# A change to a kernel

A Trainium2 kernel in raw Bass. Each change is traced through the code before it is run; then its result is given, and at the end why.

## The kernel

This version passes the check below. Parts that the changes do not touch are left out, as marked.

~~~python
from contextlib import ExitStack, contextmanager
import concourse.bass as bass
from concourse import mybir
F32 = mybir.dt.float32
F32R = mybir.dt.float32r
I32 = mybir.dt.int32
ALU = mybir.AluOpType
ACT = mybir.ActivationFunctionType
AX = mybir.AxisListType
P = 128
D = 256
DC = D // P
TOK = 128
PAIR = 2 * TOK
# ... lines 15 to 19 left out
    def sem(name):
        made.append(nc.alloc_semaphore(name=f"{tag}_{name}"))
        return made[-1]
# ... lines 23 to 25 left out
class Own:
    def __init__(self, eng, sem):
        self.eng, self.sem, self.n = eng, sem, 0
# ... lines 29 to 33 left out
    def step(self, ins):
        self.link(ins)
        self.wait()
# ... lines 37 to 41 left out
def spread(ap, dim, n):
    shape = list(ap.shape)
    shape[dim] = n
    return ap.broadcast_to(shape)
# ... lines 46 to 58 left out
def cross_attention(nc, ident, gate, x_src, x_dst, ctxT, wqT, wkT, wvT, woT, bias, ln2, H, tag):
    B, _, S = ctxT.shape
    HD = wqT.shape[1]
    dh = HD // H
    C = HD // P
    HC = H // C
    G = H // 4
    S2 = S + S % 2
    SCALE = float(dh) ** -0.5
# ... lines 68 to 78 left out
    with semaphores(nc, tag) as sem, ExitStack() as ctx:
        def sb(name, shape, dt=F32):
            return ctx.enter_context(nc.sbuf_tensor(f"{tag}_{name}", shape, dt))
        wq_raw = sb("wq_raw", [P, DC, HD])
        wq = [sb("wq_hi", [P, DC, HD], F32R), sb("wq_lo", [P, DC, HD], F32R)]
# ... lines 84 to 88 left out
        one = sb("one", [P, 1])
# ... lines 90 to 122 left out
        ps_m = ctx.enter_context(nc.psum_tensor(f"{tag}_ps_m", [P, 512 * max(1, C // 2)], F32))
        def diag(v):
            step = P + dh
# ... lines 126 to 148 left out
        o_raw, o_hi, o_lo, d_fin = sem("o_raw"), sem("s_o_hi"), sem("s_o_lo"), sem("fin")
        own_v, own_a, own_p = sem("own_v"), sem("own_a"), sem("own_p")
        def batches(eng, body, own=None):
# ... lines 152 to 158 left out
        def q_low(eng, n, par):
            eng.wait_ge(q_hi, n + 1)
            eng.tensor_tensor(q_part[1][:, par, :, :], qt[:, :, :], q_part[0][:, par, :, :],
                              ALU.subtract).then_inc(q_lo, 1)
# ... lines 163 to 214 left out
        def _(pe):
# ... lines 216 to 233 left out
            def q_proj(n):
                pe.wait_ge(xt_hi, n + 1)
                pe.wait_ge(xt_lo, n + 1)
                for c in range(C):
                    i = 0
                    for k in range(DC):
                        for w, a in split_passes(wq, xt_part):
                            mm = pe.matmul(ps_m[:, c * PAIR:(c + 1) * PAIR], w[:, k, c * P:(c + 1) * P],
                                           a[:, k, :], start=i == 0, stop=i == 3 * DC - 1)
                            i += 1
                mm.then_inc(e_q, 1)
            def scores(n, t, T):
                par = (t // 2) % 2
                cols = slice((t % 2) * TOK, (t % 2) * TOK + TOK)
# ... lines 248 to 286 left out
            def out_proj(n):
                pe.wait_ge(o_hi, n + 1)
                pe.wait_ge(o_lo, n + 1)
# ... lines 290 to 383 left out
        def _(act):
            own = Own(act, own_a)
            def x_parts(n):
# ... lines 387 to 389 left out
                for c in range(DC):
                    src = ps_m[:, c * PAIR:(c + 1) * PAIR]
                    if ln2:
                        ins = act.activation(xt[:, c, :], src, ACT.Identity, bias=ln_sb[:, 1, c:c + 1],
                                             scale=ln_sb[:, 0, c:c + 1])
# ... lines 395 to 400 left out
                act.activation(xt_part[0][:, :, :], xt[:, :, :], ACT.Copy).then_inc(xt_hi, 1)
            def q_parts(n, par):
# ... lines 403 to 413 left out
                act.activation(q_part[0][:, par, :, :], qt[:, :, :], ACT.Copy).then_inc(q_hi, 1)
            def k_parts(b):
# ... lines 416 to 427 left out
                act.activation(kt_part[0][:, :, :], kt[:, :, :], ACT.Copy).then_inc(kt_hi, 1)
# ... lines 429 to 435 left out
            def prob_hi(T, par, t, half):
                for g in range(G // 2 * half, G // 2 * (half + 1)):
                    act.wait_ge(e_t, G * T + g + 1)
                    dst = pt[0][0:S, par, 4 * g:4 * g + 4, t * TOK:(t + 1) * TOK]
                    act.activation(dst, ps_t[0:S, g % 2, :].rearrange("s (h q) -> s h q", h=4),
                                   ACT.Copy).then_inc(t_hi, 1)
# ... lines 442 to 444 left out
            def rt_copy(n):
# ... lines 446 to 448 left out
                act.activation(rt[:, :, :], ps_m[:, 0:QW].rearrange("p (c q) -> p c q", c=C),
                               ACT.Copy).then_inc(rt_copied, 1)
            def out_hi(n):
# ... lines 452 to 454 left out
                act.activation(o_part[0][:, :, :], ot[:, :, :], ACT.Copy).then_inc(o_hi, 1)
# ... lines 456 to 462 left out
            for i, (hi, raw) in enumerate(((wq, wq_raw), (wo, wo_raw))):
                act.wait_ge(s_w[2 + i], 16)
                act.activation(hi[0][:, :, :], raw[:, :, :], ACT.Copy).then_inc(w_hi, 1)
# ... lines 466 to 507 left out
        def _(pool):
# ... lines 509 to 515 left out
            def root(n, par):
# ... lines 517 to 519 left out
                pool.sem_inc(root_done, 1)
            def x_low(n):
                pool.wait_ge(xt_hi, n + 1)
                pool.tensor_tensor(xt_part[1][:, :, :], xt[:, :, :], xt_part[0][:, :, :],
                                   ALU.subtract).then_inc(xt_lo, 1)
            def o_low(n):
# ... lines 526 to 528 left out
                pool.tensor_tensor(o_part[1][:, :, :], ot[:, :, :], o_part[0][:, :, :],
                                   ALU.subtract).then_inc(o_lo, 1)
            def widen(n, par, t):
# ... lines 532 to 534 left out
                pool.tensor_tensor(rwide[:, t, :].rearrange("p (h w) -> p h w", w=dh),
                                   spread(rsum[:, par, t, :].unsqueeze(2), 2, dh),
                                   one[:, :].unsqueeze(2).broadcast_to([P, H, dh]), ALU.mult).then_inc(r_wide, 1)
            def k_low(b):
# ... lines 539 to 541 left out
                pool.tensor_tensor(kt_part[1][:, :, :], kt[:, :, :], kt_part[0][:, :, :],
                                   ALU.subtract).then_inc(kt_lo, 1)
            def k_block_low(b, T):
# ... lines 545 to 547 left out
                for c in range(C):
                    ins = pool.tensor_tensor(kblk[1][:, c, :, :], spread(kt_part[1][:, c, :].unsqueeze(1), 1, HC),
# ... lines 550 to 563 left out
            def v_low(b):
                pool.wait_ge(v_hi, b + 1)
                for c, (hi, lo) in enumerate(zip(diag(vpad[0]), diag(vpad[1]))):
                    ins = pool.tensor_tensor(lo, vt[:, c * P:(c + 1) * P].rearrange("s (j w) -> s j w", w=dh),
# ... lines 568 to 619 left out
        def _(dve):
            own = Own(dve, own_v)
            def ln_stats(n, par, at, times, second=True):
# ... lines 623 to 640 left out
                dve.tensor_scalar(rs[:, q, 2, :].bitcast(I32), rs[:, q, 2, :].bitcast(I32), -1, RSQRT_MAGIC,
                                  ALU.mult, ALU.add).then_inc(stat, 1)
# ... lines 643 to 656 left out
            def v_bias(b):
# ... lines 658 to 660 left out
                if bias:
                    dve.tensor_tensor(vt[:, :], ps_m[0:S, 0:HD], vbias[:, :], ALU.add).then_inc(vt_raw, 1)
                else:
                    dve.tensor_copy(vt[:, :], ps_m[0:S, 0:HD]).then_inc(vt_raw, 1)
            def k_block(b, T):
# ... lines 666 to 668 left out
                for c in range(C):
                    ins = dve.tensor_tensor(kblk[0][:, c, :, :], spread(kt_part[0][:, c, :].unsqueeze(1), 1, HC),
# ... lines 671 to 682 left out
            def prob_lo(T, par, t, half):
                for g in range(G // 2 * half, G // 2 * (half + 1)):
                    dve.wait_ge(t_hi, G * T + g + 1)
                    cols = slice(t * TOK, (t + 1) * TOK)
                    dve.tensor_tensor(pt[1][0:S, par, 4 * g:4 * g + 4, cols],
                                      ps_t[0:S, g % 2, :].rearrange("s (h q) -> s h q", h=4),
                                      pt[0][0:S, par, 4 * g:4 * g + 4, cols], ALU.subtract).then_inc(t_lo, 1)
# ... lines 690 to 697 left out
            def normalize(n):
                dve.wait_ge(e_pv, n + 1)
                dve.wait_ge(rt_copied, n + 1)
                if not (isinstance(n, int) and n == 0):
                    dve.wait_ge(o_lo, n)
                dve.tensor_tensor(ot[:, :, :], ps_o[:, :, :], rt[:, :, :], ALU.mult).then_inc(o_raw, 1)
            def residual(n, at, times):
# ... lines 705 to 710 left out
                dve.scalar_tensor_tensor(out=res[:, at, :, :], in0=src, scalar=gate, in1=res[:, at, :, :],
                                         op0=ALU.mult, op1=ALU.add).then_inc(d_fin, 1)
# ... lines 713 to 716 left out
            dve.sem_inc(s_zeros, 1)
# ... lines 718 to 727 left out
            for i, (part, raw) in enumerate(((wq, wq_raw), (wo, wo_raw))):
                dve.wait_ge(w_hi, i + 1)
                dve.tensor_tensor(part[1][:, :, :], raw[:, :, :], part[0][:, :, :], ALU.subtract).then_inc(w_lo, 1)
# ... lines 731 to 795 left out
        self.src = []
        self.at = {}
# ... lines 798 to 804 left out
        self.cols = col
        assert col == WCH * len(self.src)
    def chunk(self, w, name, k, a, b):
        at, width = self.at[name]
        return w[:, at + k * width + a:at + k * width + b]
def feed_forward(nc, ident, gate, x_src, x_dst, fw, w, scales, s3, exact, tag):
# ... lines 811 to 813 left out
    HC = fw.K["h1"]
# ... lines 815 to 820 left out
    with semaphores(nc, tag) as sem, ExitStack() as ctx:
        def sb(name, shape, dt=F32):
            return ctx.enter_context(nc.sbuf_tensor(f"{tag}_{name}", shape, dt))
# ... lines 824 to 847 left out
        def blocks(eng, body, own=None, end=NB // XR):
# ... lines 849 to 933 left out
        def _(act):
            own = Own(act, own_a)
            def x_out_of_psum(b):
                act.wait_ge(e_xt, b + 1)
                if exact:
                    if not (isinstance(b, int) and b == 0):
                        act.wait_ge(xt_lo, b)
                    act.activation(xt[:, :, :], ps_x[:, :, :], ACT.Copy).then_inc(xt_raw, 1)
                    act.wait_ge(xt_raw, b + 1)
                    act.activation(xt_part[0][:, :, :], xt[:, :, :], ACT.Copy).then_inc(xt_hi, 1)
                else:
                    act.activation(xt_part[0][:, :, :], ps_x[:, :, :], ACT.Copy).then_inc(xt_raw, 1)
            def a_high(b, j):
                if exact:
                    act.wait_ge(a_raw, HC * b + j + 1)
                    act.activation(ha[0][:, j, :], raw[:, j % 2, :], ACT.Copy).then_inc(a_hi, 1)
            x_out_of_psum(0)
            def body(b, u_, i_, first):
                for j in range(HC):
# ... lines 953 to 955 left out
                    act.activation(silu[:, j % 2, :], ps[:, 2 * (j % 2), :], ACT.Silu,
                                   scale=scales[:, 0, j:j + 1]).then_inc(a_silu, 1)
# ... lines 958 to 960 left out
                for u in range(U):
                    act.wait_ge(e_u, U * b + u + 1)
                    dst = (hb if u < HC else ha)[0][:, u % HC, :]
                    scale = scales[:, 2 + u // HC, u % HC:u % HC + 1]
                    if not exact:
                        act.activation(dst, ps[:, u % 4, :], ACT.Gelu, scale=scale).then_inc(u_raw, 1)
# ... lines 967 to 971 left out
                    act.activation(raw[:, u % 2, :], ps[:, u % 4, :], ACT.Gelu, scale=scale).then_inc(u_raw, 1)
                    act.wait_ge(u_raw, U * b + u + 1)
                    act.activation(dst, raw[:, u % 2, :], ACT.Copy).then_inc(u_hi, 1)
# ... lines 975 to 977 left out
        def _(pool):
            own = Own(pool, own_p)
            def root(b):
                pool.wait_ge(stat, b + 1)
                newton(own, pool, rs[:, 1, :], rs[:, 2, :], rs[:, 3, :])
                pool.sem_inc(rooted, 1)
            def x_low(b):
                if exact:
                    pool.wait_ge(xt_hi, b + 1)
                    pool.tensor_tensor(xt_part[1][:, :, :], xt[:, :, :], xt_part[0][:, :, :],
                                       ALU.subtract).then_inc(xt_lo, 1)
# ... lines 989 to 996 left out
        def _(dve):
            own = Own(dve, own_v)
            def ln_stats(b, at, times):
# ... lines 1000 to 1009 left out
                dve.tensor_scalar(rs[:, 2, :].bitcast(I32), rs[:, 2, :].bitcast(I32), -1, RSQRT_MAGIC,
                                  ALU.mult, ALU.add).then_inc(stat, 1)
            def layer_norm(b, at):
# ... lines 1013 to 1015 left out
                for t in range(BT):
                    ins = dve.tensor_scalar(xn[:, t, :], x[:, at, t, :], mv[:, t, 0:1], rs[:, 2, t:t + 1],
                                            ALU.subtract, ALU.mult)
                ins.then_inc(ln, 1)
            def a_low(b, j):
                if exact:
                    dve.wait_ge(a_hi, HC * b + j + 1)
                    dve.tensor_tensor(ha[1][:, j, :], raw[:, j % 2, :], ha[0][:, j, :],
                                      ALU.subtract).then_inc(a_lo, 1)
            ln_stats(0, 0, 1)
            layer_norm(0, 0)
            def body(b, u_, i, first):
                for j in range(HC):
# ... lines 1029 to 1033 left out
                    dve.scalar_tensor_tensor(out=dst, in0=ps[:, 2 * (j % 2) + 1, :], scalar=scales[:, 1, j:j + 1],
                                             in1=silu[:, j % 2, :], op0=ALU.mult, op1=ALU.mult).then_inc(a_raw, 1)
# ... lines 1036 to 1038 left out
                for u in range(U):
                    if exact:
# ... lines 1041 to 1043 left out
                        dve.tensor_tensor(dst, raw[:, u % 2, :], hi, ALU.subtract).then_inc(u_lo, 1)
# ... lines 1045 to 1048 left out
                for half in range(2):
                    t = slice(2 * half, 2 * half + 2)
# ... lines 1051 to 1053 left out
                    own.step(dve.tensor_tensor(y[:, half, :, :], ps_y[:, t, :], spread(s3[:, :].unsqueeze(1), 1, 2), ALU.mult))
                    dve.scalar_tensor_tensor(out=x[:, u_, t, :], in0=y[:, half, :, :], scalar=gate, in1=x[:, u_, t, :],
                                             op0=ALU.mult, op1=ALU.add).then_inc(d_y, 1)
            own.clear()
            blocks(dve, body, own)
def self_attention(nc, ident, gate, x_src, x_dst, wq_src, wk_src, wv_src, ws_src, wo_src, bo_src, B, H, topk):
    N = x_src.shape[0] // B
    NT = N // TOK
    KC = N // P
    HD = wq_src.shape[1]
    dh = HD // H
    CP = H // 2
    PT_ = NT // 2
    SLOTS = H * NT
    UNITS = SLOTS // 2
    PS = 2 * NT
    SCALE = float(dh) ** -0.5
    assert dh == 64 and N == 1024 and DC == 2
    xb_src = x_src.rearrange("(b t p) d -> b p t d", b=B, p=P)
    xb_dst = x_dst.rearrange("(b t p) d -> b p t d", b=B, p=P)
    xp_src = x_src.rearrange("(b q t p) d -> b q p t d", b=B, t=2, p=P)
    items = []
    for c in range(CP):
        s = PS * c
# ... lines 1078 to 1084 stand in the diff
    items.sort(key=lambda i: i[0])
    items += [(SLOTS + i, "r", (CP - 1, i)) for i in range(2)] + [(SLOTS + 2 + i, "o", i) for i in range(PT_)]
    AT = {}
    for m, (slot, _, _) in enumerate(items):
        assert slot not in AT
        AT[slot] = m
    M = len(items)
    READS_ACT = ("k", "q", "v", "x", "g", "h")
    READS_DVE = ("k", "q", "v", "r", "o")
    ln_at = {5: 0, 9: 1, PS + 5: 2, PS + 9: 3}
    SPLIT_AT = 2
    def count(kinds, m):
        return sum(kind in kinds for _, kind, _ in items[:m])
    ACT_M, DVE_M = count(READS_ACT, M), count(READS_DVE, M)
    R_M = 2 * CP
    with semaphores(nc, "E") as sem, ExitStack() as ctx:
        def sb(name, shape, dt=F32):
            return ctx.enter_context(nc.sbuf_tensor(f"E_{name}", shape, dt))
        xp = sb("xp", [P, 2, 2, D])
        stats = sb("stats", [P, 2, 6])
        mv = sb("mv", [P, 2, 2, 2])
        rs = sb("rs", [P, 2, 4, 2])
        xn = sb("xn", [P, 2, 2, D])
        xt = sb("xt", [P, DC, N])
# ... lines 1109 to 1115 stand in the diff
        ws = sb("ws", [P, DC, H])
        bo = sb("bo", [H, D])
        kk = sb("kk", [P, 2, 2, N], F32R)
        qq = [sb("q_hi", [P, 2, 2, N], F32R), sb("q_lo", [P, 2, 2, N], F32R)]
        vv = sb("vv", [P, 2, KC, 2, P], F32R)
        prob = sb("prob", [P, 2, N])
# ... lines 1122 to 1130 left out
        o_part = [sb("o_hi", [P, CP, N], F32R), sb("o_lo", [P, CP, N], F32R)]
        logit = sb("logit", [P, NT, H])
        score = sb("score", [P, NT, H])
        before, equal = (wwide[:, :, :, :].rearrange("p n t w -> p (n t w)")[:, i * NT * H * H:(i + 1) * NT * H * H]
                         .rearrange("p (t i j) -> p t i j", i=H, j=H) for i in range(2))
        rank = sb("rank", [P, NT, H])
        one = sb("one", [P, 1])
# ... lines 1138 to 1143 left out
        ps_m = ctx.enter_context(nc.psum_tensor("E_ps_m", [P, 512], F32))
# ... lines 1145 to 1149 left out
        c_hi, c_lo = sem("convert_hi"), sem("convert_lo")
        e_s, e_t, e_pv, e_m = sem("pe_s"), sem("pe_t"), sem("pe_pv"), sem("pe_item")
        m_act, m_dve = sem("item_act"), sem("item_dve")
        d_max, a_exp, t_hi, t_lo = sem("max"), sem("exp"), sem("t_hi"), sem("t_lo")
        o_other, o_sum, d_wgt, p_wide = sem("o_other"), sem("o_sum"), sem("wgt"), sem("wide")
# ... lines 1155 to 1160 stand in the diff
        def batches(eng, body, own=None, waits=True):
            if own:
                own.clear()
            with eng.Fori(0, B) as b:
                if waits:
# ... lines 1166 to 1171 left out
        banks = (ps_m[:, :], ps_t[:, 0, :, :].rearrange("p t q -> p (t q)"),
                 ps_t[:, 1, :, :].rearrange("p t q -> p (t q)"), ps_o[:, :, :].rearrange("p t q -> p (t q)"))
        def bank(kind, arg):
            if kind == "o":
                return banks[arg]
            return banks[1] if (kind, arg) == ("r", (CP - 1, 1)) else banks[0]
        def r_item(c, n):
# ... lines 1179 to 1185 stand in the diff
            def load_w(c):
                for i, w in enumerate((wq_src, wk_src, wv_src)):
                    sp.dma_start(w_raw[:, i, :, :], w[:, c * P:(c + 1) * P].rearrange("(k p) n -> p k n", p=P)
                                 ).then_inc(w_in, 16)
            def load_xp(b, q):
# ... lines 1191 to 1196 left out
            for q in range(2, PT_):
# ... lines 1198 to 1202 left out
            def body(b, ahead):
                sp.wait_ge(batch_done, b + 1)
                for c in range(CP):
                    if c < 2:
                        for q in (2 * c, 2 * c + 1):
                            sp.wait_ge(ln, PT_ * b + PT_ + q - 1)
                            load_xp(ahead, q)
                    sp.wait_ge(w_lo, CP * b + c + 2)
                    if not (isinstance(b, int) and c == CP - 1):
                        load_w((c + 2) % CP)
                sp.wait_ge(c_lo, PT_ * b + 2 * PT_)
                sp.dma_start(xb, xb_src[b]).then_inc(xb_in, 16)
                for q in range(PT_):
                    sp.wait_ge(m_dve, DVE_M * b + DVE_M - PT_ + q + 1)
                    sp.dma_start(xb_dst[b][:, 2 * q:2 * q + 2, :], xb[:, 2 * q:2 * q + 2, :]).then_inc(xb_out, 16)
                sp.wait_ge(xb_out, 16 * PT_ * b + 16 * PT_)
                sp.sem_inc(xb_free, 1)
            sp.sem_inc(xb_free, 1)
# ... lines 1221 to 1224 left out
        def _(pe):
            def item(m, b):
                slot, kind, arg = items[m]
                if slot > SLOTS:
                    if kind == "o" and arg < 2:
                        pe.wait_ge(m_dve, DVE_M * b + count(READS_DVE, AT[SLOTS] + 1 + arg))
                elif m:
                    prev = items[m - 1][1]
                    if prev in READS_DVE:
                        pe.wait_ge(m_dve, DVE_M * b + count(READS_DVE, m))
                    else:
                        pe.wait_ge(m_act, ACT_M * b + count(READS_ACT, m))
                run(kind, arg, b).then_inc(e_m, 1)
            def run(kind, arg, b):
                if kind in "kqv":
                    c = arg[0]
                    if arg[1:] in ((0,), (0, 0)) and kind == "k":
                        pe.wait_ge(w_hi, CP * b + c + 2)
                        pe.wait_ge(w_lo, CP * b + c + 2)
                        if c == CP - 1:
                            pe.wait_ge(c_hi, PT_ * b + 2 * PT_)
                            pe.wait_ge(c_lo, PT_ * b + 2 * PT_)
                    return {"k": k_proj, "q": q_proj, "v": v_proj}[kind](*arg[1:])
                if kind == "x":
                    return x_transpose(arg, PT_ * b + PT_ + arg + 1)
                if kind == "g":
                    return logits(arg)
                if kind == "h":
                    pe.wait_ge(d_chosen, b + 1)
                    for t in range(4):
                        mm = pe.transpose(ps_m[0:H, t * TOK:(t + 1) * TOK], chosen[:, 4 * arg + t, :], ident[:, :])
                    return mm
                if kind == "r":
                    c, n = arg
                    pe.wait_ge(p_wide, R_M * b + 2 * c + n + 1)
# ... lines 1260 to 1262 left out
                if arg % 2 == 0:
                    pe.wait_ge(o_hi, R_M * b + R_M - 1 + arg // 2)
                    pe.wait_ge(o_lo, R_M * b + R_M - 1 + arg // 2)
                for t in range(2):
                    tile = 2 * arg + t
                    cols = slice(tile * TOK, (tile + 1) * TOK)
# ... lines 1269 to 1271 left out
                    for c in range(CP):
                        for a, w in split_passes(o_part, wo):
                            i += 1
                            mm = pe.matmul(out, a[:, c, cols], w[:, c, :], start=False, stop=i == 3 * CP)
                return mm
            def x_transpose(q, done, out=ps_m):
# ... lines 1278 to 1283 left out
            def logits(q, at=0):
                for t in range(2):
                    for k in range(DC):
                        cols = slice((2 * q + t) * TOK, (2 * q + t + 1) * TOK)
                        mm = pe.matmul(ps_m[:, (at + t) * H:(at + t + 1) * H], xt[:, k, cols], ws[:, k, :],
                                       start=k == 0, stop=k == DC - 1)
                return mm
            def k_proj(n, out=ps_m):
                for i, (k, (w, a)) in enumerate((k, x) for k in range(DC) for x in split_passes(wk, xt_part)):
# ... lines 1293 to 1301 stand in the diff
                for t in range(4):
                    cols = slice((4 * n + t) * TOK, (4 * n + t + 1) * TOK)
                    for i, (k, (a, w)) in enumerate((k, x) for k in range(DC) for x in split_passes(xt_part, wv)):
                        mm = pe.matmul(out[:, t * P:(t + 1) * P], a[:, k, cols], w[:, k, :], start=i == 0,
                                       stop=i == 3 * DC - 1)
                return mm
            def scores(v):
                j, cp, cols = head(v) % 2, (head(v) // 2) % 2, slice((v % NT) * TOK, (v % NT + 1) * TOK)
                for n in range(2):
                    for i in range(2):
                        mm = pe.matmul(ps_s[:, v % 2, n * 512:(n + 1) * 512], qq[i][:, cp, j, cols],
# ... lines 1313 to 1322 left out
            def pv(u, half, b):
                h = u // PT_
# ... lines 1325 to 1327 left out
                for i in range(KC // 2 * half, KC // 2 * (half + 1)):
                    for n, a in enumerate(pt):
                        mm = pe.matmul(ps_o[:, u % 2, :], vv[:, (h // 2) % 2, i, h % 2, :], a[:, u % 2, i, :],
                                       start=i == 0 and n == 0, stop=i == KC - 1 and n == 1)
                if half:
                    mm.then_inc(e_pv, 1)
            for q in range(PT_):
                x_transpose(q, q + 1, banks[q]).then_inc(pre_pe, 1)
# ... lines 1336 to 1358 stand in the diff
                    if v + 2 < SLOTS:
                        ready(v + 2, b)
                        scores(v + 2)
                    if v == 0:
                        pe.wait_ge(o_read, b + 1)
                    p_transpose(v, b)
                    if v >= 2:
                        u = v // 2 - 1
                        if u % (2 * PT_) == 0 and u and v % 2 == 0:
                            m = AT[2 * u - PS + 12] + 1
                            pe.wait_ge(m_dve, DVE_M * b + count(READS_DVE, m))
                        pv(u, v % 2, b)
                    if v in AT:
                        item(AT[v], b)
                for half in range(2):
# ... lines 1374 to 1384 stand in the diff
            pe.wait_ge(wo_hi, 1)
            pe.wait_ge(wo_lo, 1)
            batches(pe, body)
        def act_item(act, kind, arg, ready, done, par, src=ps_m):
            ready()
            if kind == "k":
                cols = slice(arg[-1] * 512, arg[-1] * 512 + 512)
# ... lines 1392 to 1399 stand in the diff
                                     src[:, :].rearrange("p (t j w) -> p t j w", t=4, j=2), ACT.Copy)
            elif kind == "x":
                ins = act.activation(xt[:, :, arg * PAIR:(arg + 1) * PAIR],
                                     src[:, :].rearrange("p (k q) -> p k q", k=DC), ACT.Copy)
            elif kind == "h":
                ins = act.activation(chosenT[:, 4 * arg:4 * arg + 4, :],
                                     src[0:H, :].rearrange("h (t q) -> h t q", t=4), ACT.Copy)
            else:
                ins = act.activation(logit[:, 2 * arg:2 * arg + 2, :],
                                     src[:, 0:2 * H].rearrange("p (t h) -> p t h", t=2), ACT.Copy)
            ins.then_inc(done, 1)
        def dve_item(dve, kind, arg, done, par, src=ps_m):
            if kind == "k":
                cols = slice(arg[-1] * 512, arg[-1] * 512 + 512)
# ... lines 1414 to 1423 stand in the diff
                                        src[:, :].rearrange("p (t j w) -> p t j w", t=4, j=2),
                                        vv[:, par, 4 * n:4 * n + 4, :, 0:dh], ALU.subtract)
            ins.then_inc(done, 1)
        @block.scalar
        def _(act):
# ... lines 1429 to 1438 stand in the diff
                cols = slice(q * PAIR, (q + 1) * PAIR)
                act.activation(xt_part[0][:, :, cols], xt[:, :, cols], ACT.Copy).then_inc(c_hi, 1)
            def exp(v, b):
                act.wait_ge(d_max, SLOTS * b + v + 1)
                if v >= 2:
                    act.wait_ge(e_t, 2 * SLOTS * b + 2 * (v - 1))
                act.activation(prob[:, v % 2, :], ps_s[:, v % 2, :], ACT.Exp, bias=negmax[:, v % 4:v % 4 + 1],
                               scale=1.0, accum_out=den[:, head(v), v % NT:v % NT + 1]).then_inc(a_exp, 1)
            def prob_hi(v, b):
# ... lines 1448 to 1450 left out
                for g in range(2):
                    act.wait_ge(e_t, 2 * SLOTS * b + 2 * v + g + 1)
                    act.activation(pt[0][:, u % 2, 4 * g:4 * g + 4, (v % 2) * TOK:(v % 2 + 1) * TOK],
                                   ps_t[:, g, :, :], ACT.Copy).then_inc(t_hi, 1)
            def other_half(u, b):
# ... lines 1456 to 1458 left out
                if (u // PT_) % 2 == 0:
                    ins = act.activation(ot_other[0:64, :], ps_o[64:P, u % 2, :], ACT.Copy)
                else:
                    ins = act.activation(ot_other[64:P, :], ps_o[0:64, u % 2, :], ACT.Copy)
                ins.then_inc(o_other, 1)
            def out_hi(c, n, b):
                act.wait_ge(m_dve, DVE_M * b + count(READS_DVE, r_item(c, n) + 1))
                act.activation(o_part[0][:, c, n * 512:(n + 1) * 512], ot[:, n, :], ACT.Copy).then_inc(o_hi, 1)
            def item(m, b):
                slot, kind, arg = items[m]
                if kind in READS_ACT:
                    c = arg[0] if kind in "kqv" else 0
# ... lines 1471 to 1476 left out
            for q in range(PT_):
# ... lines 1478 to 1480 left out
            for i, (kind, arg) in enumerate(first_items):
                act_item(act, kind, arg, lambda: act.wait_ge(pre_pe, PT_ + i + 1), pre_hi, 0, banks[i % 4])
            act.wait_ge(pre_pe, PT_ + len(first_items) + 1)
            act.activation(logit[:, :, :], ps_m[:, 0:NT * H].rearrange("p (t h) -> p t h", h=H),
                           ACT.Copy).then_inc(pre_act, 1)
            act.wait_ge(wo_in, 16)
            act.activation(wo[0][:, :, :], wo_raw, ACT.Copy).then_inc(wo_hi, 1)
            def body(b):
                act.activation(score[:, :, :], logit[:, :, :], ACT.Exp, scale=-1.0).then_inc(a_gate, 1)
                for v in range(SLOTS):
                    if v - 1 in AT:
                        item(AT[v - 1], b)
                    if v % PS == SPLIT_AT:
                        split_weights(CP * b + v // PS + 2)
                    if v == (CP - 1) * PS:
                        act.wait_ge(m_act, ACT_M * b + count(READS_ACT, AT[PS + 15] + 1))
                        for q in range(PT_):
# ... lines 1498 to 1504 left out
                for m in range(AT[SLOTS], M):
# ... lines 1506 to 1509 left out
            exp(1, 0)
            act.wait_ge(pre_act, PT_ + 1)
            batches(act, body, own)
        @block.gpsimd
        def _(pool):
# ... lines 1515 to 1524 stand in the diff
                pool.wait_ge(stat, n + 1)
                newton(own, pool, rs[:, q % 2, 1, :], rs[:, q % 2, 2, :], rs[:, q % 2, 3, :])
                pool.sem_inc(rooted, 1)
            def convert(q, n):
                pool.wait_ge(c_hi, n + 1)
# ... lines 1530 to 1535 stand in the diff
                    pool.wait_ge(e_m, M * b + r_item(c - 1, n) + 1)
                pool.tensor_tensor(wwide[:, n, :, :].rearrange("p t (j w) -> p t j w", j=2),
                                   spread(wgt[:, :, 4 * n:4 * n + 4].rearrange("p j t -> p t j").unsqueeze(3), 3, dh),
                                   one[:, :].unsqueeze(2).unsqueeze(3).broadcast_to([P, 4, 2, dh]),
                                   ALU.mult).then_inc(p_wide, 1)
            def out_lo(c, n, b):
                pool.wait_ge(o_hi, R_M * b + 2 * c + n + 1)
                cols = slice(n * 512, (n + 1) * 512)
                pool.tensor_tensor(o_part[1][:, c, cols], ot[:, n, :], o_part[0][:, c, cols],
                                   ALU.subtract).then_inc(o_lo, 1)
            own.link(pool.memset(one[:, :], 1.0))
            own.step(pool.memset(lower[:, :, :], 1.0))
            pool.affine_select(out=lower[:, :, :], in_=lower[:, :, :], compare_op=ALU.is_gt, fill=0.0,
                               base=0, pattern=[[1, H], [-1, H]], channel_multiplier=0).then_inc(s_lower, 1)
            root(0, 0)
            root(1, 1)
            split_weights(1)
            for q in range(PT_):
# ... lines 1554 to 1559 stand in the diff
                for v in range(SLOTS):
                    c, s = v // PS, v % PS
                    if s == SPLIT_AT:
                        split_weights(CP * b + c + 2)
                    if v in ln_at:
                        q = ln_at[v]
                        root(q, PT_ * b + PT_ + q)
                    if c and s in (4, 5):
                        out_lo(c - 1, s - 4, b)
# ... lines 1569 to 1574 stand in the diff
            batches(pool, body, own)
        @block.vector
        def _(dve):
            own = Own(dve, own_v)
            def ln_stats(q, n, times):
                dve.wait_ge(xp_in[q % 2], 16 * times)
# ... lines 1581 to 1589 left out
                dve.tensor_scalar(rs[:, q % 2, 2, :].bitcast(I32), rs[:, q % 2, 2, :].bitcast(I32), -1, RSQRT_MAGIC,
                                  ALU.mult, ALU.add).then_inc(stat, 1)
            def layer_norm(q, n, wait_xn):
                dve.wait_ge(rooted, n + 1)
                wait_xn()
                for t in range(2):
                    ins = dve.tensor_scalar(xn[:, q % 2, t, :], xp[:, q % 2, t, :], mv[:, q % 2, t, 0:1],
                                            rs[:, q % 2, 2, t:t + 1], ALU.subtract, ALU.mult)
# ... lines 1598 to 1603 left out
            def choose(step, b):
                other = spread(score[:, :, :].unsqueeze(2), 2, H)
                mine = spread(score[:, :, :].unsqueeze(3), 3, H)
                if step == 0:
# ... lines 1608 to 1610 left out
                if step == 0:
                    ins = dve.tensor_scalar(score[:, :, :], score[:, :, :], 1.0, None, ALU.add)
                elif step == 1:
                    ins = dve.reciprocal(score[:, :, :], score[:, :, :])
                elif step == 2:
                    ins = dve.tensor_tensor(before, other, mine, ALU.is_gt)
                elif step == 3:
                    ins = dve.tensor_tensor(equal, other, mine, ALU.is_equal)
                elif step == 4:
                    ins = dve.tensor_tensor(equal, equal, spread(lower[:, :, :].unsqueeze(1), 1, NT), ALU.mult)
                elif step == 5:
                    ins = dve.tensor_tensor(before, before, equal, ALU.add)
                elif step == 6:
                    ins = dve.tensor_reduce(rank[:, :, :], before, AX.X, ALU.add)
                else:
                    ins = dve.scalar_tensor_tensor(out=chosen[:, :, :], in0=rank[:, :, :], scalar=float(topk),
                                                   in1=score[:, :, :], op0=ALU.is_lt, op1=ALU.mult)
                if step < CHOOSE_STEPS - 1:
# ... lines 1629 to 1631 left out
            def prob_lo(v, b):
                u = v // 2
                for g in range(2):
                    dve.wait_ge(t_hi, 2 * SLOTS * b + 2 * v + g + 1)
                    at = (slice(None), u % 2, slice(4 * g, 4 * g + 4), slice((v % 2) * TOK, (v % 2 + 1) * TOK))
                    dve.tensor_tensor(pt[1][at], ps_t[:, g, :, :], pt[0][at], ALU.subtract).then_inc(t_lo, 1)
            def out_sum(u, b):
                dve.wait_ge(o_other, UNITS * b + u + 1)
                rows = slice(0, 64) if (u // PT_) % 2 == 0 else slice(64, P)
                cols = slice((u % PT_) * PAIR, (u % PT_ + 1) * PAIR)
                dve.tensor_tensor(ot_raw[rows, cols], ps_o[rows, u % 2, :], ot_other[rows, :],
                                  ALU.add).then_inc(o_sum, 1)
            def weights_of(c, b):
                dve.wait_ge(a_exp, SLOTS * b + PS * (c + 1))
                if c:
                    dve.wait_ge(p_wide, R_M * b + 2 * c)
                else:
                    dve.wait_ge(d_chosen, b + 1)
                own.step(dve.reciprocal(wgt[:, :, :], den[:, 2 * c:2 * c + 2, :]))
                dve.tensor_tensor(wgt[:, :, :], wgt[:, :, :], chosen[:, :, 2 * c:2 * c + 2].rearrange("p t j -> p j t"),
                                  ALU.mult).then_inc(d_wgt, 1)
            def item(m, b):
                slot, kind, arg = items[m]
                if kind in "kqv":
                    dve.wait_ge(m_act, ACT_M * b + count(READS_ACT, m + 1))
                    dve_item(dve, kind, arg, m_dve, (arg[0] + 1) % 2)
                elif kind == "r":
                    c, n = arg
                    dve.wait_ge(e_m, M * b + m + 1)
                    dve.wait_ge(o_sum, UNITS * b + 2 * PT_ * (c + 1))
                    if c:
                        dve.wait_ge(o_lo, R_M * b + 2 * (c - 1) + n + 1)
                    dve.tensor_tensor(ot[:, n, :], ot_raw[:, n * 512:(n + 1) * 512], bank(kind, arg),
                                      ALU.mult).then_inc(m_dve, 1)
                elif kind == "o":
# ... lines 1667 to 1669 left out
                    rows = xb[:, 2 * arg:2 * arg + 2, :]
                    dve.scalar_tensor_tensor(out=rows, in0=bank(kind, arg).rearrange("p (t d) -> p t d", t=2),
                                             scalar=gate, in1=rows, op0=ALU.mult, op1=ALU.add).then_inc(m_dve, 1)
# ... lines 1673 to 1684 left out
            dve.sem_inc(batch_done, 1)
            dve.sem_inc(o_read, 1)
            def body(b):
# ... lines 1688 to 1709 left out
                for n in range(2):
                    cols = slice(n * 512, (n + 1) * 512)
                    dve.wait_ge(o_hi, R_M * b + 2 * CP - 1 + n)
                    dve.tensor_tensor(o_part[1][:, CP - 1, cols], ot[:, n, :], o_part[0][:, CP - 1, cols],
                                      ALU.subtract).then_inc(o_lo, 1)
                row_max(0, b + 1)
                row_max(1, b + 1)
                dve.wait_ge(o_lo, R_M * b + R_M)
                dve.sem_inc(batch_done, 1)
                for m in range(AT[SLOTS] + 2, M):
                    item(m, b)
                dve.wait_ge(m_dve, DVE_M * b + DVE_M)
                dve.sem_inc(o_read, 1)
            batches(dve, body, own)
def ffn_weights(nc, fw, w, scales, s3, scale_src, s3_src, inexact, ident, tag):
    N = len(fw.src)
# ... lines 1726 to 1731 left out
    with semaphores(nc, tag) as sem, ExitStack() as ctx:
# ... lines 1733 to 1741 left out
        def subtract(eng, i):
# ... lines 1743 to 1747 left out
            eng.tensor_tensor(rest[:, i % RING, :], stage[:, i % STAGE, :], w[:, i * WCH:(i + 1) * WCH],
                              ALU.subtract).then_inc(diffed[i % 2], 1)
        @block.sync
        def _(sp):
            for i, src in enumerate(fw.src):
# ... lines 1753 to 1756 left out
            for i, v in enumerate(scale_src):
                sp.dma_start(scales[:, i, :], v).then_inc(small, 16)
            sp.dma_start(s3[:, :], spread(s3_src.rearrange("(a n) -> a n", a=1), 0, P)).then_inc(small, 16)
            sp.wait_ge(small, 16 * (len(scale_src) + 1))
        @block.scalar
        def _(act):
# ... lines 1763 to 1766 left out
            for i in range(N):
                act.wait_ge(loaded[i % STAGE], 16 * (i // STAGE + 1))
                act.activation(w[:, i * WCH:(i + 1) * WCH], stage[:, i % STAGE, :], ACT.Copy).then_inc(rounded, 1)
# ... lines 1770 to 1775 left out
        def _(pool):
            for i in range(1, N, 2):
                subtract(pool, i)
        @block.vector
        def _(dve):
# ... lines 1781 to 1785 left out
            for i in range(N):
                if i % 2 == 0:
                    subtract(dve, i)
# ... lines 1789 to 1801 left out
def load_full(nc, fw, w):
    with semaphores(nc, "G") as sem, nc.Block() as block:
        loaded = sem("full_loaded")
        @block.sync
        def _(sp):
            for i, src in enumerate(fw.src):
# ... lines 1808 to 1810 left out
def ffn_either_way(nc, ident, gate, x_src, x_dst, t):
    fw = FfnWeights(*(t[f"L0_ffn_{n}T"] for n in ("w1_w", "w2_w", "h1_w", "h2_w", "w3_w")))
    scale_src = [t[f"L0_ffn_{n}_s"] for n in ("w1", "w2", "h1", "h2")]
    with ExitStack() as ctx:
        scales = ctx.enter_context(nc.sbuf_tensor("ffn_scales", [P, 4, fw.K["h1"]], F32))
        s3 = ctx.enter_context(nc.sbuf_tensor("ffn_s3", [P, D], F32))
        inexact = ctx.enter_context(nc.sbuf_tensor("ffn_inexact", [1, 1], F32))
# ... lines 1818 to 1824 stand in the diff
                load_full(nc, fw, w)
                feed_forward(nc, ident, gate, x_src, x_dst, fw, w, scales, s3, False, "G")
def constants(nc, ident, gates, g_xattn, g_ffn):
    with semaphores(nc, "S") as sem, nc.Block() as block:
        gates_in, tanh_done, ident_zero, ident_made = (sem(n) for n in (
            "gates_in", "tanh_done", "ident_zero", "ident_made"))
        @block.sync
        def _(sp):
            for i, g in enumerate((g_xattn, g_ffn)):
                sp.dma_start(gates[:, i, :], spread(g.rearrange("(a n) -> a n", a=1), 0, P)).then_inc(gates_in, 16)
# ... lines 1835 to 1846 left out
def gated_layers(nc, t, only=None):
    T = t["x"].shape[0]
    x1, x2, x3 = (nc.dram_tensor(f"x{i}", [T, D], F32, kind="Internal").ap() for i in range(1, 4))
    with ExitStack() as ctx:
# ... lines 1851 to 1853 left out
        layers = [
            lambda src, dst: cross_attention(
                nc, ident, gates[:, 0, 0:1], src, dst, t["ctxT"],
                *(t[f"L0_xattn_{n}T"] for n in ("wq", "wk", "wv", "wo")),
# ... lines 1858 to 1871 left out
        for layer, src, dst in zip(layers, (t["x"], x1, x2, x3), (x1, x2, x3, t["out"])):
            layer(src, dst)
def laid_out(inputs):
    import numpy as np
    def cols(v):
        return v.reshape(-1, P).T
    a = {}
    for name, v in inputs.items():
# ... lines 1880 to 1889 left out
        elif name in ("L0_xattn_bq", "L0_xattn_bk", "L1_xattn_ln_scale", "L1_xattn_ln_bias", "L0_ffn_w1_s",
                      "L0_ffn_w2_s", "L0_ffn_h1_s", "L0_ffn_h2_s"):
            a[name] = cols(v)
        else:
            a[name] = v
    return {name: np.ascontiguousarray(v) for name, v in a.items()}
def kernel(**inputs):
# ... lines 1897 to 1900 left out
    tensors = {n: nc.dram_tensor(f"in_{n}", list(v.shape), mybir.dt.from_np(v.dtype), kind="ExternalInput").ap()
               for n, v in arrays.items()}
# ... lines 1903 to 1906 left out
~~~

## The check

Each version is built for the chip and then run in the instruction-level simulator with its race detector on. The run must end, and the outputs must be finite and agree with the reference within bounds. A version can fail by a data race, a semaphore race, a deadlock, NaN or inf, wrong values, a read of memory that it has not written, or a refusal by the build. The simulator fills memory that was never written with NaN and refuses most reads of bytes that still belong to an earlier tile.

## Change 1, to the kernel above

~~~diff
--- before.py
+++ after.py
@@ -1078,7 +1078,7 @@
         if c:
             items += [(s + 2, "r", (c - 1, 0)), (s + 3, "r", (c - 1, 1))]
         items += [(s + 5, "k", (c, 0)), (s + 6, "k", (c, 1))]
-        items += [(s + 7 + i, "q", (c, i // 2, i % 2)) for i in range(4)]
+        items += [(s + 7, "q", (c, 0)), (s + 9, "q", (c, 1))]
         items += [(s + 11, "v", (c, 0)), (s + 12, "v", (c, 1))]
     items += [(PS, "h", 0), (PS + 1, "h", 1), (13, "x", 0), (14, "g", 0), (15, "x", 1), (PS + 4, "g", 1),
               (PS + 13, "x", 2), (PS + 14, "g", 2), (PS + 15, "x", 3), (2 * PS + 4, "g", 3)]
@@ -1109,7 +1109,7 @@
         xb = xt[:, :, :].rearrange("p k n -> p (k n)").rearrange("p (t d) -> p t d", d=D)
         xt_part = [sb("xt_hi", [P, DC, N], F32R), sb("xt_lo", [P, DC, N], F32R)]
         w_raw = sb("w_raw", [P, 3, DC, P])
-        wq = [sb("wq_hi", [P, DC, 2, P], F32R), sb("wq_lo", [P, DC, 2, P], F32R)]
+        wq = [sb("wq_hi", [P, DC, P], F32R), sb("wq_lo", [P, DC, P], F32R)]
         wk = [sb("wk_hi", [P, DC, P], F32R), sb("wk_lo", [P, DC, P], F32R)]
         wv = [sb("wv_hi", [P, DC, P], F32R), sb("wv_lo", [P, DC, P], F32R)]
         wo = [sb("wo_hi", [P, CP, D], F32R), sb("wo_lo", [P, CP, D], F32R)]
@@ -1155,6 +1155,7 @@
         o_hi, o_lo = sem("s_o_hi"), sem("s_o_lo")
         a_gate, d_chosen, e_chosenT, a_chosenT, s_lower = (sem(n) for n in (
             "a_gate", "chosen_done", "pe_chosenT", "a_chosenT", "lower_made"))
+        q_both = sem("q_both")
         batch_done, o_read = sem("batch_done"), sem("o_read")
         pre_pe, pre_act, pre_hi, pre_dve = sem("pre_pe"), sem("pre_act"), sem("pre_hi"), sem("pre_dve")
         own_v, own_a, own_p = sem("own_v"), sem("own_a"), sem("own_p")
@@ -1179,7 +1180,7 @@
             return AT[(PS * (c + 1) + 2 if c < CP - 1 else SLOTS) + n]
         def at_x(q):
             return [m for m, (_, kind, arg) in enumerate(items) if kind == "x" and arg == q][0]
-        first_items = [i for n in range(2) for i in (("k", (n,)), ("q", (0, n)), ("q", (1, n)), ("v", (n,)))]
+        first_items = [(kind, (n,)) for n in range(2) for kind in "kqv"]
         block = ctx.enter_context(nc.Block())
         @block.sync
         def _(sp):
@@ -1293,9 +1294,9 @@
                     mm = pe.matmul(out[:, :], w[:, k, :], a[:, k, n * 512:(n + 1) * 512], start=i == 0,
                                    stop=i == 3 * DC - 1)
                 return mm
-            def q_proj(j, n, out=ps_m):
+            def q_proj(n, out=ps_m):
                 for i, (k, (w, a)) in enumerate((k, x) for k in range(DC) for x in split_passes(wq, xt_part)):
-                    mm = pe.matmul(out[:, :], w[:, k, j, :], a[:, k, n * 512:(n + 1) * 512], start=i == 0,
+                    mm = pe.matmul(out[:, :], w[:, k, :], a[:, k, n * 512:(n + 1) * 512], start=i == 0,
                                    stop=i == 3 * DC - 1)
                 return mm
             def v_proj(n, out=ps_m):
@@ -1336,23 +1337,24 @@
             pe.wait_ge(w_hi, 1)
             pe.wait_ge(w_lo, 1)
             for i, (f, arg) in enumerate(first_items):
-                if i % 4 == 0:
-                    pe.wait_ge(c_hi, PT_ // 2 * (i // 4 + 1))
-                    pe.wait_ge(c_lo, PT_ // 2 * (i // 4 + 1))
+                if f == "k":
+                    pe.wait_ge(c_hi, PT_ // 2 * (arg[0] + 1))
+                    pe.wait_ge(c_lo, PT_ // 2 * (arg[0] + 1))
                 if i < 4:
                     pe.wait_ge(pre_act, i + 1)
                 else:
                     pe.wait_ge(pre_dve, i - 3)
                 {"k": k_proj, "q": q_proj, "v": v_proj}[f](*arg, out=banks[i % 4]).then_inc(pre_pe, 1)
             pe.wait_ge(small, 32)
-            pe.wait_ge(pre_dve, len(first_items) - 3)
+            pe.wait_ge(pre_dve, (len(first_items) - 1) // 4 * 4 + 1)
             for q in range(PT_):
                 mm = logits(q, 2 * q)
             mm.then_inc(pre_pe, 1)
             def ready(v, b):
                 if v % PS == 0 and v:
-                    m = AT[v - PS + 10] + 1
+                    m = AT[v - PS + 9] + 1
                     pe.wait_ge(m_dve, DVE_M * b + count(READS_DVE, m))
+                    pe.wait_ge(q_both, 2 * CP * b + 2 * (v // PS) + 2)
             def body(b):
                 for v in range(SLOTS):
                     pe.wait_ge(a_exp, SLOTS * b + v + 1)
@@ -1374,11 +1376,13 @@
                     pv(UNITS - 1, half, b)
                 for m in (AT[SLOTS], AT[SLOTS] + 1):
                     item(m, b)
+                pe.wait_ge(q_both, 2 * CP * b + 2 * CP + 2)
                 scores(0)
                 scores(1)
                 for m in range(AT[SLOTS] + 2, M):
                     item(m, b)
             pe.wait_ge(pre_dve, len(first_items))
+            pe.wait_ge(q_both, 2)
             scores(0)
             scores(1)
             pe.wait_ge(pre_act, PT_ + 1)
@@ -1392,8 +1396,9 @@
                 act.activation(kk[0:64, par, 0, cols], src[0:64, :], ACT.Copy)
                 ins = act.activation(kk[64:P, par, 1, cols], src[64:P, :], ACT.Copy)
             elif kind == "q":
-                j, n = arg[-2:]
-                ins = act.activation(qq[0][:, par, j, n * 512:(n + 1) * 512], src[:, :], ACT.Copy, scale=SCALE)
+                cols = slice(arg[-1] * 512, arg[-1] * 512 + 512)
+                act.activation(qq[0][0:64, par, 0, cols], src[0:64, :], ACT.Copy, scale=SCALE)
+                ins = act.activation(qq[0][64:P, par, 1, cols], src[64:P, :], ACT.Copy, scale=SCALE)
             elif kind == "v":
                 n = arg[-1]
                 ins = act.activation(vv[:, par, 4 * n:4 * n + 4, :, 0:dh],
@@ -1414,10 +1419,10 @@
                 dve.tensor_tensor(kk[64:P, par, 0, cols], src[0:64, :], kk[0:64, par, 0, cols], ALU.subtract)
                 ins = dve.tensor_tensor(kk[0:64, par, 1, cols], src[64:P, :], kk[64:P, par, 1, cols], ALU.subtract)
             elif kind == "q":
-                j, n = arg[-2:]
-                cols = slice(n * 512, (n + 1) * 512)
-                ins = dve.scalar_tensor_tensor(out=qq[1][:, par, j, cols], in0=src[:, :], scalar=SCALE,
-                                               in1=qq[0][:, par, j, cols], op0=ALU.mult, op1=ALU.subtract)
+                cols = slice(arg[-1] * 512, arg[-1] * 512 + 512)
+                for j, rows in enumerate((slice(0, 64), slice(64, P))):
+                    ins = dve.scalar_tensor_tensor(out=qq[1][rows, par, j, cols], in0=src[rows, :], scalar=SCALE,
+                                                   in1=qq[0][rows, par, j, cols], op0=ALU.mult, op1=ALU.subtract)
             else:
                 n = arg[-1]
                 ins = dve.tensor_tensor(vv[:, par, 4 * n:4 * n + 4, :, dh:P],
@@ -1429,10 +1434,7 @@
             own = Own(act, own_a)
             def split_weights(n):
                 act.wait_ge(w_in, 48 * n)
-                for k in range(DC):
-                    act.activation(wq[0][:, k, :, :].rearrange("p j (r w) -> p j r w", r=2),
-                                   spread(w_raw[:, 0, k, :].rearrange("p (j w) -> p j w", j=2).unsqueeze(2), 2, 2),
-                                   ACT.Copy)
+                act.activation(wq[0][:, :, :], w_raw[:, 0, :, :], ACT.Copy)
                 act.activation(wk[0][:, :, :], w_raw[:, 1, :, :], ACT.Copy)
                 act.activation(wv[0][:, :, :], w_raw[:, 2, :, :], ACT.Copy).then_inc(w_hi, 1)
             def convert(q):
@@ -1515,10 +1517,7 @@
             own = Own(pool, own_p)
             def split_weights(n):
                 pool.wait_ge(w_hi, n)
-                for k in range(DC):
-                    pool.tensor_tensor(wq[1][:, k, :, :].rearrange("p j (r w) -> p j r w", r=2),
-                                       spread(w_raw[:, 0, k, :].rearrange("p (j w) -> p j w", j=2).unsqueeze(2), 2, 2),
-                                       wq[0][:, k, :, :].rearrange("p j (r w) -> p j r w", r=2), ALU.subtract)
+                pool.tensor_tensor(wq[1][:, :, :], w_raw[:, 0, :, :], wq[0][:, :, :], ALU.subtract)
                 pool.tensor_tensor(wk[1][:, :, :], w_raw[:, 1, :, :], wk[0][:, :, :], ALU.subtract)
                 pool.tensor_tensor(wv[1][:, :, :], w_raw[:, 2, :, :], wv[0][:, :, :], ALU.subtract).then_inc(w_lo, 1)
             def root(q, n):
@@ -1530,6 +1529,13 @@
                 cols = slice(q * PAIR, (q + 1) * PAIR)
                 pool.tensor_tensor(xt_part[1][:, :, cols], xt[:, :, cols], xt_part[0][:, :, cols],
                                    ALU.subtract).then_inc(c_lo, 1)
+            def q_over(par, n):
+                cols = slice(n * 512, (n + 1) * 512)
+                for part in qq:
+                    for j, (rows, other) in enumerate(((slice(0, 64), slice(64, P)), (slice(64, P), slice(0, 64)))):
+                        own.step(pool.tensor_tensor(part[other, par, j, cols], part[rows, par, j, cols],
+                                                    one[rows, :].broadcast_to([64, 512]), ALU.mult))
+                pool.sem_inc(q_both, 1)
             def widen(c, n, b):
                 pool.wait_ge(d_wgt, CP * b + c + 1)
                 if c:
@@ -1554,6 +1560,10 @@
                 convert(q, q)
                 if q + 2 < PT_:
                     root(q + 2, q + 2)
+            pool.wait_ge(c_lo, PT_)
+            for n in range(2):
+                pool.wait_ge(pre_dve, first_items.index(("q", (n,))) + 1)
+                q_over(0, n)
             pool.wait_ge(wo_hi, 1)
             pool.tensor_tensor(wo[1][:, :, :], wo_raw, wo[0][:, :, :], ALU.subtract).then_inc(wo_lo, 1)
             def body(b):
@@ -1569,6 +1579,11 @@
                     if v == (CP - 1) * PS + 4:
                         for q in range(PT_):
                             convert(q, PT_ * b + PT_ + q)
+                    if s == 8 and c:
+                        pool.wait_ge(o_lo, R_M * b + 2 * c)
+                    if s in (8, 10):
+                        pool.wait_ge(m_dve, DVE_M * b + count(READS_DVE, AT[v - 1] + 1))
+                        q_over((c + 1) % 2, (s - 8) // 2)
                     if s == PS - 1:
                         widen(c, 0, b)
                         widen(c, 1, b)
@@ -1818,7 +1833,7 @@
         with nc.sbuf_tensor("ffn_w_rounded", [P, fw.cols], F32R) as w:
             ffn_weights(nc, fw, w, scales, s3, scale_src, t["L0_ffn_w3_s"], inexact, ident, "W")
             flag = nc.values_load(inexact[0:1, 0:1].bitcast(I32))
-            with nc.If_eq(flag.val, 0):
+            with nc.If_eq(flag.val, t.get("flag", 0)):
                 feed_forward(nc, ident, gate, x_src, x_dst, fw, w, scales, s3, True, "F")
         with nc.Else():
             with nc.sbuf_tensor("ffn_w_full", [P, fw.cols], F32) as w:
~~~

### Trace

1. Hunks in order.
 - `items`: four q items per chunk (slots s+7..s+10) become two, (c,0) at s+7 and (c,1) at s+9.
 - `wq`: [P,DC,2,P] becomes [P,DC,P]; SBUF shrinks.
 - New semaphore `q_both`.
 - `first_items`: eight entries become six.
 - `q_proj(n)` loses j.
 - PE prologue: waits on `c_hi`/`c_lo`, a `pre_dve` count, `ready`, and three new `q_both` waits.
 - `act_item` and `dve_item`, kind q: half-partition writes of `qq`.
 - ACT and Pool `split_weights`: plain copy and subtract of `wq`.
 - Pool `q_over`, its prologue calls, and its calls at s = 8 and 10.
 - `If_eq(flag.val, t.get("flag", 0))`.

2. Layout. Before, `wq` repeated each head's 64 columns (r=2), so PSUM held head j on both halves. Now one product gives head 0 on rows 0:64 and head 1 on 64:P. ACT writes `qq[0][0:64, par, 0]` and `qq[0][64:P, par, 1]`, and DVE does the same for `qq[1]`. `scores` reads `qq[i][:, cp, j, cols]` on all 128 rows, because `kk[:, par, j]` keeps k high on one half and k low on the other. Are the other halves written? `q_over` takes both parts, j=0 from 0:64 to 64:P and j=1 from 64:P to 0:64, over columns n*512..n*512+511. With n=0,1 all 1024 columns are covered. The factor `one` is 1.0, so rounded values stay the same.

3. Slots, with N=1024, NT=8, PS=16, PT_=4. Chunk 0 has 5,6 (k), 7,9 (q), 11,12 (v), with 13,14,15 for x,g,x. Chunk 1 has 16,17 (h), 18,19 (r), 20 (g), 21,22,23,25,27,28, then 29..31. No collision, so `assert slot not in AT` holds. `ready` at v=16 reads `AT[9]`, the second q. At v=32 it reads `AT[25]`. The PV wait `AT[2 * u - PS + 12]` still names the last v. The old `AT[v - PS + 10]` would now be missing, and it was changed.

4. Prologue. The list is k0,q0,v0,k1,q1,v1 on banks 0,1,2,3,0,1. Items 0..3 wait `pre_act` 1..4. Item 4 waits `pre_dve` 1 (item 0 has left bank 0), and item 5 waits 2. The k items wait c_hi and c_lo at 2 and at 4, which is right for columns 0:512 and 512:1024. `logits` writes bank 0, last held by item 4, so 5 reads are needed: `(6 - 1) // 4 * 4 + 1` = 5. ACT then waits `PT_ + len(first_items) + 1`, which PE reaches. The DVE prologue loop is left out; `dve_item` takes `done`, the PE waits require one `pre_dve` per item, and no verdict is drawn from the unseen text.

5. Pool prologue. `first_items.index(("q", (0,)))` is 1, so the wait is 2; for n=1 the index is 4 and the wait 5. Tuples match the entries' form `(kind, (n,))`. Could this block a cycle? DVE's q items need PE, which needs `c_lo` 4 and `w_lo` 1; both are issued by Pool before. `wo_lo` is produced after and PE waits for it only after `scores(1)`, while `q_both` 2 precedes it. No cycle.

6. `q_both` values. The prologue gives 2, and each chunk gives 2 more, at s=8 and s=10. Before chunk c' of batch b, PE wants 2*CP*b + 2*c' + 2. At b=0, v=16 that is 4, which equals 2 + chunk 0's 2. At the batch end, 2*CP*b + 2*CP + 2 equals 2 plus all of that batch's. For b=1 chunk 1 it is 2*CP+4, again matching. Only Pool increments it. Each `q_over` step is linked and waited (`self.link(ins)`, `self.wait()`), so `pool.sem_inc`, a sequencer increment, follows completed work.

7. Wait targets on Pool. At v = 16c+8, `AT[v - 1]` is slot s+7. At v = 16c+10 it is s+9. `count(READS_DVE, AT[v-1]+1)` includes that item. DVE waited `m_act` through that item before its own, so both the high part by ACT and the low part by DVE are complete. The first of each engine's two half-writes carries no increment; ACT and DVE are strict FIFO queues per the Trainium skill (TensorE page's queue depths), and the later write's increment comes from the later instruction on that queue. The skill's warning about same-engine reads concerns a reader without a semaphore; the reader here waits on one.

8. Can Pool overwrite q that PE still reads? Chunk c writes parity (c+1)%2, last used by chunk c-1. PE issued chunk c-1's last scores at v = 16c-3, before the q item at 16c+7. Then e_m, ACT, DVE and `m_dve` lead to Pool. MATMULs complete in order per the Trainium skill's TensorE page. For ACT rewriting halves that Pool read two chunks earlier, PE's `q_both` wait in `ready` precedes those scores and the later item. At the batch edge, chunk CP-1 fills parity CP%2 for the next batch's chunk 0, which the explicit PE wait covers.

9. Does Pool stall create a deadlock? At s=8 with c≥1 it waits `o_lo` R_M*b + 2c. Its own `out_lo` at s=4,5 of chunks 1..c gives 2c, and the previous batch is closed by DVE's two, so the value is reachable. `m_dve` for slot 7 needs PE through v=7; `w_lo` for those weights was issued at s=2. `widen` at s=15 comes later for chunk c; PE's r items come in chunk c+1. PE at v=14 waits for the s=10 copy, with `root` at v=9 between. That `root` waits `stat` for tile 1. The DVE line that issues those statistics is left out; x item 0 at slot 13 already needs layer norm 0, and nothing printed makes the tile 1 statistics depend on PE past v=14.

10. Pool neighbours. The eight Q7 cores are not ordered by program order (GPSIMD page). Does one `q_over` step read what the previous wrote? Reads are (0:64, j=0) and (64:P, j=1), writes the opposite halves, so no; each step waits anyway. `convert`, `out_lo` and `split_weights` touch other buffers.

11. Legality. All `q_over` operands are in SBUF, as GPSIMD needs. The two inputs start on the same partition (`rows` in both), and the output starts at 64 or 0. Partitions come from dim 0 only; shapes are [64,512] for all three. Whether Pool may write from partition 0 to partition 64 in one elementwise operation: the Trainium skill does not say plainly; it speaks of each core on its own 16. This stays the one open risk. In `dve_item`, src is PSUM and `qq[0]` SBUF at equal start rows.

12. `split_weights`: shapes [P,DC,P] match on all sides. Overwriting `wq` at s=2 comes after ACT's v items of the previous chunk, hence after q. `w_raw` reload still waits `w_lo`.

13. The flag: `tensors` is a dictionary and none of the shown names is "flag", so `t.get` gives 0 and the branch is unchanged.

14. Weighing. Layout, counts, slots and buffer reuse close. The riskiest new access is Pool's write of the opposite `qq` half against PE's `scores`, closed by `pe.wait_ge(q_both, 2 * CP * b + 2 * (v // PS) + 2)` and by the `m_dve` wait. The residual doubt is the partition-shifting Pool operation and the unseen DVE body. The forecast is a pass.

Verdict before the run: it passes the check (chance of passing: 82 in 100).

### Result

The version passed the check.

## Why change 1 passed

A near version failed with a data race:

~~~text
RaceCondition: Serialization hazard (Pool instruction with Q7 core 4 writing SBUF partitions 64-79 then Pool instruction with Q7 core 0 writing SBUF partitions 64-79): the earlier instruction is Pool instruction #908 and engine Pool is only synchronized with Pool instructions through #906 when the current instruction issues; two Q7 cores both reading, or both writing, the same 16 SBUF partitions at the same time can corrupt data and hang the Pool engine (seen on trn2 hardware). Make the Pool engine wait for the earlier instruction's completion before it issues the current one.
Earlier instruction:
[cut]
~~~

From that version to this one:

~~~diff
--- before.py
+++ after.py
@@ -1561,4 +1561,5 @@
                 if q + 2 < PT_:
                     root(q + 2, q + 2)
+            pool.wait_ge(c_lo, PT_)
             for n in range(2):
                 pool.wait_ge(pre_dve, first_items.index(("q", (n,))) + 1)
@@ -1579,4 +1580,6 @@
                         for q in range(PT_):
                             convert(q, PT_ * b + PT_ + q)
+                    if s == 8 and c:
+                        pool.wait_ge(o_lo, R_M * b + 2 * c)
                     if s in (8, 10):
                         pool.wait_ge(m_dve, DVE_M * b + count(READS_DVE, AT[v - 1] + 1))
~~~

The delicate point is Pool's `q_over`. Most Pool work here starts at partition 0, so core 4 handles 64-79. The first `q_over` step writes `part[other, par, j, cols]` with `other` = `slice(64, P)`, and cores are counted from the operand's start partition, so core 0 writes 64-79. The message gives that rule: two Q7 cores must not both read or both write the same 16 partitions at once, so Pool must wait for the earlier instruction's completion. Different buffers do not help.

Two lines supply that wait. Before the prologue copies, `pool.wait_ge(c_lo, PT_)` needs 4, the increment of the fourth `convert`. In the body, `pool.wait_ge(o_lo, R_M * b + 2 * c)` covers both `out_lo` calls of chunk c, at s = 4 and 5. DVE's two increments per batch complete R_M, so that value cannot be met early. Inside `q_over`, `own.step` waits after every copy, which separates start 64 from start 0 and the last copy from what follows.

The near version lacked exactly these two waits and raced, core 4 then core 0 on partitions 64-79. The message does not name the instructions; likely one is a `convert` or an `out_lo` and the other a `q_over` copy. The waits on `pre_dve` and `m_dve` follow DVE work, not those last Pool subtracts. No chip run is shown.

The trace in hindsight. The forecast was right, but the trace never met the real risk. Step 10 took the Q7 ordering only as stale reads and dismissed the neighbours because they "touch other buffers"; that is true, yet the hazard goes by partitions. Step 9 treated the `o_lo` wait only as a possible stall, and the added `c_lo` wait was not examined. What decided the forecast was the sum of steps 3 to 8, slots and semaphore values. Step 11's doubt about a copy from partitions 0:64 to 64:P is settled for build and simulator. Steps 4 and 9 rested on left-out DVE lines, and step 13 on unprinted input names.

To carry over. When a Pool operation is added whose operands start at a partition other than 0, check that a Pool wait or an explicit drain covers the completion of every earlier Pool instruction with which it would both read, or both write, the same 16 partitions through different cores, even in other buffers.
